# A change to a kernel

A Trainium2 kernel in Tile. Each change is traced through the code before it is run; then its result is given, and at the end why.

## The kernel

This version passes the check below. Parts that the changes do not touch are left out, as marked.

~~~python
import math
from contextlib import ExitStack
import concourse.bass as bass
import concourse.tile as tile
from concourse import mybir
from concourse.masks import make_causal_mask, make_identity
from concourse._compat import with_exitstack
F32 = mybir.dt.float32
U8 = mybir.dt.uint8
U32 = mybir.dt.uint32
AF = mybir.ActivationFunctionType
ALU = mybir.AluOpType
AX = mybir.AxisListType
PSUM = bass.MemoryType.PSUM
P = 128
B, T, C = 8, 256, 256
H = 16
ROPE, NOPE, DH, VH = 64, 32, 96, 32
QL, KVL = 96, 32
KEEP = 64
HG, NHG = 4, 4
KX = T + KEEP
N0 = P + KEEP
RMS_EPS = 1e-6
LN_EPS = 1e-5
XH = 16
FILL = 1e8
E, HID = 8, 1024
NHC = HID // P
NEG = -1e30
LOWEST = -3.4028234663852886e38
QSCALE = 1.0 / math.sqrt(DH)
AHEAD = 4
ENGINES = {
# ... lines 35 to 40 left out
def free_size(ap):
    return math.prod(ap.shape[1:])
class Op:
    def __init__(self, engine, us, outs, ins, issue, lag=0.0, size=0):
        self.engine, self.us, self.issue, self.lag, self.size = engine, us, issue, lag, size
        self.writes = [k for x in outs for k in Op.blocks(x)]
        self.reads = [k for x in ins for k in Op.blocks(x)]
    @staticmethod
    def blocks(ap):
        if ap.space not in ON_CHIP:
            return []
        row = ap.ap[0][0]
        lo = ap.offset % row if row else 0
        hi = lo + sum(step * (n - 1) for step, n in ap.ap[1:])
        name = ap.tensor.name
        if ap.space == PSUM:
            return [(name, PSUM)]
        return [(name, b) for b in range(lo // 512, hi // 512 + 1)]
ON_CHIP = (bass.MemoryType.SB, PSUM)
class Issuer:
    def __init__(self, name, engine, cost):
        self.name, self.engine, self.cost = name, engine, cost
    def __getattr__(self, kind):
        def make(*args, **kw):
            given = list(args) + list(kw.values())
            aps = [x for x in given if isinstance(x, bass.AP)]
            outs = [kw["out"]] if "out" in kw else [args[0]]
            if kw.get("accum_out") is not None:
                outs.append(kw["accum_out"])
            ins = [x for x in aps if all(x is not y for y in outs)]
            us = self.cost(kind, max(free_size(x) for x in aps), kw)
            return Op(self.name, us, outs, ins, lambda: getattr(self.engine, kind)(*args, **kw))
        return make
def dve_us(kind, n, kw):
    return {"bn_stats": 0.43, "bn_aggr": 0.2, "reciprocal": 0.2 + 0.005 * n}.get(kind, 0.15 + 0.00106 * n)
def act_us(kind, n, kw):
    if kind == "copy":
        return 0.17 + 0.00083 * n
    return 0.29 + 0.0008 * n + (0.22 if kw.get("accum_out") is not None else 0.0)
def pool_us(kind, n, kw):
    if kind == "tensor_tensor":
        return 1.0 if n <= 4 else 0.2 + 0.00166 * n
    return 0.2 + (0.004 if kind == "tensor_scalar" else 0.0012) * n
class Machine:
    def __init__(self):
        self.free = dict.fromkeys(("PE", "DVE", "ACT", "POOL", "SP"), 0.0)
        self.written, self.used, self.touched = {}, {}, {}
        self.slots, self.tag, self.pending, self.given = {}, {}, {}, {}
        self.transfers = 0.0
        self.reserved = {}
        self.urgent = None
        self.threads = []
    def pool(self, pool, bufs):
        def tile_(shape, tag, name, dtype=F32):
            key = (id(pool), tag)
            if key not in self.slots:
                self.slots[key] = [0.0] * bufs
            t = pool.tile(shape, dtype, tag=tag, name=name, bufs=bufs)
            self.tag[t.tensor.name] = self.pending[t.tensor.name] = key
            return t
        return tile_
    def release(self, *tiles):
        for t in tiles:
            name = t.tensor.name
            self.slots[self.tag[name]].append(self.touched[name])
    def claim(self, *tiles):
        names = [t.tensor.name for t in tiles]
        def take():
            keys = [self.pending[n] for n in names]
            short = [k for k in keys if len(self.slots[k]) - self.reserved.get(k, 0) < keys.count(k)]
            for k in short:
                self.reserved[k] = self.reserved.get(k, 0) + 1
            if short:
                return False
            for n in names:
                self.take(n)
            return True
        return take
    def take(self, name):
        slots = self.slots[self.pending.pop(name)]
        self.given[name] = min(slots)
        slots.remove(min(slots))
    def start(self, op):
        t = self.free[op.engine]
        for name, b in op.reads:
            if (name, b) not in self.written:
                return math.inf
            eng, at = self.written[name, b]
            t = max(t, at + (0.0 if eng == op.engine else 0.15))
            if b == PSUM and (name, b) in self.used:
                eng, at = self.used[name, b]
                t = max(t, at + (0.0 if eng == op.engine else 0.1))
        for name, b in op.writes:
            if name in self.pending:
                slots = self.slots[self.pending[name]]
                if len(slots) <= self.reserved.get(self.pending[name], 0):
                    return math.inf
                t = max(t, min(slots) + 0.1)
            else:
                t = max(t, self.given.get(name, -1.0) + 0.1)
            eng, at = self.used.get((name, b), ("", 0.0))
            t = max(t, at + (0.0 if eng == op.engine else 0.1))
            eng, at = self.written.get((name, b), ("", 0.0))
            t = max(t, at + (0.0 if eng == op.engine else 0.15))
        return t
    def commit(self, op, t):
        for name, _ in op.writes:
            if name in self.pending:
                self.take(name)
        op.issue()
        end = self.free[op.engine] = t + op.us
        if op.size:
            self.transfers = max(self.transfers, end) + op.size / 250e3
            end = self.transfers + 2.0
        end += op.lag
        for k in op.reads:
            self.used[k] = (op.engine, max(end, self.used.get(k, ("", 0.0))[1]))
            self.touched[k[0]] = max(end, self.touched.get(k[0], 0.0))
        for k in op.writes:
            self.written[k] = (op.engine, end)
            self.touched[k[0]] = max(end, self.touched.get(k[0], 0.0))
    def thread(self, rank, gen):
        self.threads.append([rank, gen, None])
    def run(self):
        threads = self.threads
        def advance(th):
            th[2] = next(th[1], None)
            if th[2] is None:
                threads.remove(th)
# ... lines 170 to 205 left out
def decoder_layer(ctx: ExitStack, tc: tile.TileContext, a: dict, out: bass.AP):
# ... lines 207 to 209 left out
    V = Issuer("DVE", nc.vector, dve_us)
    A = Issuer("ACT", nc.scalar, act_us)
    G = Issuer("POOL", nc.gpsimd, pool_us)
    def dma(out, in_, queue="SP"):
        engine = {"SP": nc.sync, "ACT": nc.scalar}[queue]
        on_chip = out if out.space in ON_CHIP else in_
        outs = [out] if on_chip is out else []
        ins = [in_] if on_chip is in_ else []
        size = math.prod(on_chip.shape) * (1 if on_chip.dtype == U8 else 4)
        return Op(queue, 0.5, outs, ins, lambda: engine.dma_start(out=out, in_=in_), size=size)
    def mm(out, lhsT, rhs, start=True, stop=True, share=1):
        us = 2 * 0.00084 * max(free_size(rhs), free_size(lhsT)) / share
        return Op(
            "PE",
            us,
            [out],
            [lhsT, rhs],
            lambda: nc.tensor.matmul(out, lhsT, rhs, start=start, stop=stop, skip_group_check=share > 1),
            lag=0.17,
        )
    def tr(out, in_):
        n = in_.shape[0]
        return Op("PE", 0.11, [out], [in_], lambda: nc.tensor.transpose(out, in_, ident[:n, :n]), lag=0.17)
    def group(ops, extra=0.0):
        op = Op("PE", sum(o.us for o in ops) + extra, [], [], lambda: [o.issue() for o in ops], lag=0.17)
        op.writes = list(dict.fromkeys(k for o in ops for k in o.writes))
        op.reads = list(dict.fromkeys(k for o in ops for k in o.reads))
        return op
    def copied(dst, src):
        return V.tensor_copy(dst, src), A.copy(dst, src)
    const = ctx.enter_context(tc.tile_pool(name="const", bufs=1))
    sb = ctx.enter_context(tc.tile_pool(name="sb", bufs=1))
    ps = ctx.enter_context(tc.tile_pool(name="ps", bufs=1, space=PSUM))
    small = ctx.enter_context(tc.tile_pool(name="small", bufs=4))
    one, two, three, eight = (m.pool(sb, n) for n in (1, 2, 3, 8))
    mtile_ = m.pool(ps, 8)
    m.urgent = (id(ps), "m")
    def mtile(shape, name):
        return mtile_(shape, "m", name)
    def fixed(name, shape, dtype=F32):
        return const.tile(shape, dtype, tag=name, name=name)
    def tiny(name, shape, dtype=F32, bufs=2):
        return small.tile(shape, dtype, tag=name, name=name, bufs=bufs)
    done = set()
    def seen(*key):
        return lambda: (key if len(key) > 1 else key[0]) in done
    ident = fixed("ident", [P, P])
    make_identity(nc, ident)
# ... lines 258 to 262 left out
    nc.vector.memset(nhalf, -0.5)
    iota = fixed("iota", [P, KEEP])
    nc.gpsimd.iota(
        iota, pattern=[[1, KEEP]], base=0, channel_multiplier=0, allow_small_or_imprecise_dtypes=True
    )
    for t in (ident, causal, nhalf, iota):
        for k in Op.blocks(t[:]):
            m.written[k] = ("", 0.0)
    def kp(x):
        return x.rearrange("(k p) c -> p k c", p=P)
    wgi = fixed("wgi", [P, 2, 4])
    wA = fixed("wA", [P, 2, QL + KVL])
    gcol = fixed("gcol", [P, 1])
    wkr = fixed("wkr", [P, 2, ROPE])
    tab = fixed("tab", [P, 2, T])
    wvs = fixed("wvs", [P, 2, H * VH])
    wvw = fixed("wvw", [P, 2, H * VH])
    wq = fixed("wq", [P, 1, NHG, 3, HG * 32])
    wkw = fixed("wkw", [P, 2, NHG, 3, HG * 32])
    wks = fixed("wks", [P, 2, NHG, 3, HG * 32])
    wkv = fixed("wkv", [64, 2, 2, P])
    gkv = fixed("gkv", [64, 1])
    wkr4 = fixed("wkr4", [P, 4, HG, 32])
    wo = fixed("wo", [P, 4, C])
    xWq = fixed("xWq", [P, 2, 512])
    xWk = fixed("xWk", [P, 2, 512])
    xWv = fixed("xWv", [P, 2, C])
    xb = fixed("xb", [P, 9])
    bv = fixed("bv", [P, C])
    bo = fixed("bo", [P, C])
    wr = fixed("wr", [P, 2, E])
    br = fixed("br", [P, E])
    b1 = fixed("b1", [P, E * NHC])
    b2 = fixed("b2", [E, C])
    qb = fixed("qb", [P, 4])
    vs = fixed("vs", [P, 2, H * VH])
    vx = fixed("vx", [P, 2, H, 32])
    wos = fixed("wos", [P, 2, C])
    def setup():
        yield dma(wgi, kp(a["w_gi"]))
        yield from load_sequence(0)
        yield dma(wA, kp(a["w_lora"]))
        yield dma(wkr, kp(a["w_krope"]))
        for j in range(HG):
            yield dma(tab[bass.ts(j, 32)], a["rope"][0:32, 1])
        done.add("tab")
        yield dma(gcol, a["g_norm"])
        for n in range(2):
            yield dma(gkv[bass.ts(n, 32)], a["g_norm"][QL:P])
        done.add("inputs")
        yield seen("staged", 0)
        up = a["w_up"][QL:P, 0 : 2 * H * VH].rearrange("r (v g n c) -> n v r g c", v=2, n=2, c=P)
        for n in range(2):
            for v in range(2):
                yield dma(wkv[bass.ts(n, 32), :, v], up[n, v])
        done.add("latent weights")
        yield dma(wvw, kp(a["w_winv"]))
        yield dma(wvs, kp(a["w_selv"]))
        done.add("setup")
    def zeros():
        yield G.memset(vs[KEEP:P, 0], 0.0)
        yield G.memset(vs[0:KEEP, 1], 0.0)
        yield V.tensor_scalar(
            wkr4,
            wkr.rearrange("p k (i r) -> p (k i) r", r=32).unsqueeze(2).to_broadcast([P, 4, HG, 32]),
            1.0 / H,
            None,
            ALU.mult,
        )
        yield seen("heads", 0, 0)
        yield G.memset(vx, 0.0)
        yield dma(wo, a["w_proj"].rearrange("(g p) c -> p g c", p=P))
        yield dma(xWk, kp(a["xWk"]))
        yield dma(xb, a["xb"])
        yield dma(xWv, kp(a["xWv"]))
        yield dma(bv, a["bv"].partition_broadcast(P))
        done.add("ctx weights")
        yield dma(xWq, kp(a["xWq"]))
        yield dma(bo, a["bo"].partition_broadcast(P))
        rows = a["xWo"].rearrange("(g i j d) c -> j i d g c", i=2, j=4, d=XH)
        for j in range(4):
            for i in range(2):
                yield dma(wos[bass.ds(32 * j + XH * i, XH)], rows[j, i])
        yield V.tensor_scalar(qb, xb[:, 0:4], 0.25, None, ALU.mult)
        done.add("query weights")
        yield dma(wr, kp(a["Wr"]))
        yield dma(br, a["br"].partition_broadcast(P))
        yield dma(b1, a["b1"])
        yield dma(b2, a["b2"])
        done.add("router weights")
    def rearrange(g):
        todo = (
            (wq, a["w_up"][0:QL], QL, 1, lambda o, i: V.tensor_scalar(o, i, QSCALE, None, ALU.mult)),
            (wkw, a["w_wink"], P, 2, A.copy),
            (wks, a["w_selk"], P, 2, G.tensor_copy),
        )
        staged = []
        yield seen("staged", g - 1) if g else seen("inputs")
        if g:
            yield seen("setup")
        for w, src, rows, k, _ in todo:
            t = three([P, 2, HG * DH], ("w1", "w2")[g % 2], "stage")
            staged.append(t)
            yield dma(t[0:rows, 0:k], src[:, bass.ts(g, HG * DH)].rearrange("(k p) c -> p k c", p=rows))
        done.add(("staged", g))
        for t, (w, src, rows, k, copy) in zip(staged, todo):
            for i in range(k):
                yield copy(
                    w[0:rows, i, g].rearrange("p i (h r) -> p i h r", h=HG),
                    t[0:rows, i].rearrange("p (h i r) -> p i h r", i=3, r=32),
                )
            m.release(t)
        done.add(("parts", g))
    xTs, xrs, cTs, w1s, w2s = {}, {}, {}, {}, {}
    def load_sequence(s):
        xTs[s] = t = three([P, 2, T], "xT", "xT")
        yield dma(t, kp(a["xT"][:, bass.ts(s, T)]))
        xrs[s] = t = three([P, 2, C], "xr", "xr")
        yield dma(t, a["x"][bass.ts(s, T), :].rearrange("(t p) c -> p t c", p=P))
        done.add(("x", s))
    def load_x():
        yield seen("heads", 0, 1)
        for s in range(1, B):
            yield from load_sequence(s)
    def load_c():
        yield seen("heads", 0, 0)
        for s in range(B):
            t = one([P, 2, T], "cT", "cT")
            yield dma(t, kp(a["ctxT"][:, bass.ts(s, T)]))
            cTs[s] = t
    def load_w(kept, tag, shape, source):
        yield seen("parts", NHG - 1)
        for n in range(B * E * 2):
            t = three(shape, tag, tag)
            yield dma(t, source(n // 2 % E, n % 2))
            kept[n] = t
    def rsqrt(dst, src, n):
        return G.tensor_tensor(dst, src, nhalf[:, :n], ALU.pow)
    def layernorm(xr):
        mv = tiny("mv", [P, 2, 2], bufs=3)
        rstd = tiny("rstd", [P, 2], bufs=3)
        for i in range(2):
            st = tiny("st", [P, 6], bufs=3)
            yield V.bn_stats(st, xr[:, i, :])
            yield V.bn_aggr(mv[:, i, :], st)
        var = tiny("var", [P, 2], bufs=3)
        yield V.tensor_scalar(var, mv[:, :, 1], LN_EPS, None, ALU.add)
        yield rsqrt(rstd, var, 2)
        for i in range(2):
            yield V.tensor_scalar(
                xr[:, i], xr[:, i], mv[:, i, 0:1], rstd[:, i : i + 1], ALU.subtract, ALU.mult
            )
    def transpose_rows(xT, xr):
        pt = mtile([P, 2, T], "ptx")
        yield group([tr(pt[:, k, bass.ts(i, P)], xr[:, i, bass.ts(k, P)]) for k in range(2) for i in range(2)])
        yield copied(xT, pt)
        m.release(pt)
    def turn(dst, src, n):
        yield seen("tab")
        full = two([P, 2, 2, T], "turn", "turn")
# ... lines 423 to 429 left out
        def like(d, x):
            return x if len(d.shape) == 2 else x.rearrange("p (c t) -> p c t", c=2)
# ... lines 432 to 434 left out
    def window(k, i):
        first = k[:, i, 0:P]
        return bass.AP(first.tensor, first.offset, [first.ap[0], [N0, 2], first.ap[1]])
    def strided(t, lo, step, count, n):
        first = t[..., lo : lo + n]
        return bass.AP(first.tensor, first.offset, [*first.ap[:-1], [step, count], first.ap[-1]])
    def weigh(t, f):
        for _ in range(len(t.shape) - len(f.shape)):
            f = f.unsqueeze(len(f.shape))
        return G.tensor_tensor(t, t, f.to_broadcast(list(t.shape)), ALU.mult)
    pro = {}
    def selection(s, d):
        xT, xr = xTs[s], xrs[s]
        sc = one([1, T], "sc", "sc")
# ... lines 449 to 476 left out
        yield group(
            [
                mm(pg[:, k, :], xr[:, i, bass.ts(k, P)], hot[:, i, :], i == 0, i == 1)
                for k in range(2)
                for i in range(2)
            ]
        )
        m.release(hot)
        yield V.tensor_copy(selT, pg.unsqueeze(2).to_broadcast([P, 2, 2, KEEP]))
        m.release(pg)
        d["selT"] = selT
        done.add(("selected", s))
        if s:
            yield seen("products", s - 1, NHG - 1)
        pv = mtile([P, H * VH], "pvs")
        yield group(
            [mm(pv, selT[:, k].rearrange("p i s -> p (i s)"), wvs[:, k, :], k == 0, k == 1) for k in range(2)]
        )
        for i in range(2):
            yield copied(vs[bass.ts(i, KEEP), i], pv[bass.ts(i, KEEP)])
        m.release(pv)
        done.add(("selected values", s))
    def latents(s, d):
        xT = xTs[s]
        lat = two([P, 2, P], "turn", "lat")
        yield m.claim(lat)
        pl = mtile([P, 2, P], "pl")
        yield group([mm(pl[:, i, :], xT[:, k, bass.ts(i, P)], wA[:, k, :], k == 0, k == 1) for i in range(2) for k in range(2)])
        yield copied(lat, pl)
        m.release(pl)
        sq = two([P, 2, P], "turn", "sq")
        yield G.tensor_tensor(sq, lat, lat, ALU.mult)
        ms = tiny("ms", [P, 2, 2])
        rs = tiny("rs", [P, 2, 2])
        parts = ((0, QL), (QL, P))
        for w, (lo, hi) in enumerate(parts):
            yield V.tensor_reduce(ms[:, w, :], sq[:, :, lo:hi], AX.X, ALU.add)
        m.release(sq)
        for w, (lo, hi) in enumerate(parts):
            yield V.tensor_scalar(ms[:, w, :], ms[:, w, :], 1.0 / (hi - lo), RMS_EPS, ALU.mult, ALU.add)
        yield rsqrt(rs.rearrange("p a b -> p (a b)"), ms.rearrange("p a b -> p (a b)"), 4)
        lT = one([P, T], "lT", "lT")
        lk = one([64, T], "lk", "lk")
        yield m.claim(lT, lk)
        yield seen("inputs")
        twice = two([P, 2, 2, 32], "turn", "twice")
        yield V.tensor_tensor(
            lat[:, :, 0:QL], lat[:, :, 0:QL], rs[:, 0, :].unsqueeze(2).to_broadcast([P, 2, QL]), ALU.mult
        )
        yield V.tensor_tensor(
            twice,
            lat[:, :, QL:P].unsqueeze(2).to_broadcast([P, 2, 2, 32]),
            rs[:, 1, :].unsqueeze(2).unsqueeze(3).to_broadcast([P, 2, 2, 32]),
            ALU.mult,
        )
        plt = mtile([P, 2, T], "plt")
        yield group([tr(plt[0:QL, 0, bass.ts(i, P)], lat[:, i, 0:QL]) for i in range(2)])
        yield group([tr(plt[0:64, 1, bass.ts(i, P)], twice[:, i].rearrange("p n c -> p (n c)")) for i in range(2)])
        m.release(lat, twice)
        yield V.tensor_scalar(lT[0:QL], plt[0:QL, 0], gcol[0:QL], None, ALU.mult)
        yield V.tensor_scalar(lk, plt[0:64, 1], gkv, None, ALU.mult)
        m.release(plt)
        d["lT"], d["lk"] = lT, lk
        done.add(("latent", s))
        lx = one([P, 2, T], "lx", "lx")
        yield m.claim(lx)
        pk = mtile([P, 2, T], "pkr")
        for i in range(2):
            yield group(
                [
                    mm(pk[:, i], wkr4[:, 2 * k + i].rearrange("p h r -> p (h r)"), xT[:, k, :], k == 0, k == 1)
                    for k in range(2)
                ]
            )
        yield from turn([lx[:, 0], lx[:, 1]], pk, T)
        m.release(pk)
        d["lx"] = lx
        done.add(("shared", s))
# ... lines 555 to 567 left out
        yield A.activation(gate, gate, AF.Exp, scale=1.0 / T, accum_out=gm[:, 1:2])
# ... lines 569 to 572 left out
    def each(rank, make):
        def gen():
            for s in range(B):
                yield rank + AHEAD * s
                yield seen("x", s)
                yield from make(s, pro.setdefault(s, {}))
        m.thread(rank, gen())
# ... lines 580 to 594 left out
                pq = mtile([P, 2, T], "pq")
# ... lines 596 to 626 left out
                pv = mtile([P, 2, P], "pv")
# ... lines 628 to 639 left out
    def latent_pairs(name):
        for s in range(B):
            yield 2 + AHEAD * s
            d = pro.setdefault(s, {})
            for g in range(2):
# ... lines 645 to 665 left out
                if name != "kn" and g == 1:
                    yield seen("kn", s, 1)
                    m.release(lk)
    def scores(h, d, g, st, which):
        spans = ((0, N0), (N0, N0 + P)) if which == 0 else ((0, P), (P, T))
        ops = []
        for qt, (lo, n) in enumerate(spans):
            for i in range(3):
                for j in range(HG):
# ... lines 675 to 677 left out
                    else:
                        key = d["kn", g // 2][rows, g % 2, 0:n] if i == 2 else d["lx"][rows, i, 0:n]
                    ops.append(
                        mm(st[j][:, lo : lo + n], h["q"][rows, i, bass.ts(qt, P)], key, i == 0, i == 2, share=4)
                    )
        return group(ops, 0.1)
    def first():
        for s in range(B):
            yield 2 + AHEAD * s
            d = pro.setdefault(s, {})
            for g in range(NHG):
                yield seen("heads", s, g)
                h = heads[s, g]
                for which, name in enumerate(("pr", "pl")):
                    if which:
                        yield seen("shared", s)
                        yield seen("kn", s, g // 2)
                    t = three([P, HG, 4 - which, P], "p", name)
                    yield m.claim(t)
                    st = [mtile([P, 2 * T], "s") for _ in range(HG)]
                    yield m.claim(*st)
                    yield scores(h, d, g, st, which)
                    if which:
                        m.release(h["q"])
                        if g % 2:
                            m.release(d["kn", g // 2])
                        if g == NHG - 1:
                            m.release(d["lx"])
                    else:
                        m.release(h["kx"])
                    for j in range(HG):
                        yield V.tensor_tensor(t[:, j, 0:3], strided(st[j], 0, P if which else N0, 3, P), causal, ALU.add)
                        if not which:
                            yield copied(t[:, j, 3].rearrange("p (q k) -> p q k", q=2), strided(st[j], P, N0, 2, KEEP))
                        m.release(st[j])
                    h[name] = t
# ... lines 714 to 754 left out
    def turned(h, name, srcs):
        n = len(srcs)
        t = one([P, HG, n, P], "pt", name)
        yield m.claim(t)
        for j in range(HG):
            pt = mtile([P, n, P], "pt")
            yield group([tr(pt[:, c, :], x[:, j]) for c, x in enumerate(srcs)])
            yield copied(t[:, j], pt)
            m.release(pt)
        h[name] = t
    def products():
        for s in range(B):
            yield 3 + AHEAD * s
            oT = None
            for g in range(NHG):
                yield seen("weighed", "pr", s, g)
                yield seen("weighed", "pl", s, g)
                yield seen("selected values", s)
                yield seen("values", s, g)
                yield seen("vl", s, g // 2)
                vl = pro[s]["vl", g // 2][:, g % 2].rearrange("p (i c) -> p i c", i=2)
                if g == 0:
                    oT = two([P, NHG, T], "oT", "oT")
                    yield m.claim(oT)
                yield lambda: not lock
                lock.append(1)
                h = heads[s, g]
                yield from turned(h, "pa", [h["pr"][:, :, c] for c in range(4)])
                m.release(h["pr"])
                o = mtile([P, T], "o")
                def times(blocks, first, last):
                    ops = []
                    for n, (lo, hi, v, src, c) in enumerate(blocks):
                        for j in reversed(range(HG)):
                            ops.append(
                                mm(
                                    o[bass.ts(j, 32), lo:hi],
                                    v(j),
                                    src[:, j, c : c + (hi - lo) // P].rearrange("p c t -> p (c t)"),
                                    first and n == 0,
                                    last and n == len(blocks) - 1,
                                    share=4,
                                )
                            )
                    return group(ops, 0.3)
                yield times(
                    (
                        (0, T, lambda j: h["vw"][:, 0, bass.ts(j, VH)], h["pa"], 0),
                        (P, T, lambda j: h["vw"][:, 1, bass.ts(j, VH)], h["pa"], 2),
                        (0, P, lambda j: vs[:, 0, bass.ts(HG * g + j, VH)], h["pa"], 3),
                        (P, T, lambda j: vs[:, 1, bass.ts(HG * g + j, VH)], h["pa"], 3),
                    ),
                    True,
                    False,
                )
                m.release(h["pa"])
                yield from turned(h, "pb", [h["pl"][:, :, c] for c in (2, 0, 1)])
                m.release(h["pl"])
                yield times(
                    (
                        (P, T, lambda j: vl[:, 1, bass.ts(j, VH)], h["pb"], 0),
                        (0, T, lambda j: vl[:, 0, bass.ts(j, VH)], h["pb"], 1),
                    ),
                    False,
                    True,
                )
                m.release(h["pb"], h["vw"])
                if g % 2:
                    m.release(pro[s]["vl", g // 2])
# ... lines 824 to 827 left out
            pro[s]["oT"] = oT
    def projected(s, oT, w):
        xr = xrs[s]
        for i in range(2):
            py = mtile([P, C], "pyo")
            n = w.shape[1]
            yield group([mm(py, oT[:, g, bass.ts(i, P)], w[:, g, :], g == 0, g == n - 1) for g in range(n)])
            yield V.tensor_tensor(xr[:, i, :], py, xr[:, i, :], ALU.add)
            m.release(py)
        m.release(oT)
    def between():
        for s in range(B):
            yield 1 + AHEAD * s
            yield seen("products", s, NHG - 1)
            yield lambda: "oT" in pro[s]
            yield from projected(s, pro[s]["oT"], wo)
            yield from layernorm(xrs[s])
            yield from transpose_rows(xTs[s], xrs[s])
            done.add(("middle", s))
    xa = {}
    def context():
        for s in range(B):
# ... lines 850 to 860 left out
            for g0 in (0, 2):
                pk = mtile([P, 2, T], "xpk")
                for i in range(2):
                    yield group([mm(pk[:, i], xWk[:, k, bass.ts(g0 + i, P)], cT[:, k, :], k == 0, k == 1) for k in range(2)])
                for i in range(2):
                    g = g0 + i
                    yield V.scalar_tensor_tensor(kx[:, g, :], pk[:, i], xb[:, 4 + g : 5 + g], keep, ALU.add, ALU.mult)
                m.release(pk)
            m.release(keep)
            d["kx"] = kx
            if s:
                yield seen("x products", s - 1, NHG - 1)
            pv = mtile([P, 2, C], "xpv")
            for i in range(2):
                yield group([mm(pv[:, i], cT[:, k, bass.ts(i, P)], xWv[:, k, :], k == 0, k == 1) for k in range(2)])
            m.release(cT)
            for i in range(2):
                for n in range(2):
                    yield V.tensor_tensor(
                        vx[:, i].rearrange("p (g n j) d -> p g n j d", n=2, j=HG)[:, :, n, :, bass.ts(n, XH)],
                        pv[:, i].rearrange("p (g n j d) -> p g n j d", n=2, j=HG, d=XH)[:, :, n],
                        bv.rearrange("p (g n j d) -> p g n j d", n=2, j=HG, d=XH)[:, :, n],
                        ALU.add,
                    )
            m.release(pv)
            done.add(("context", s))
    def second():
        for s in range(B):
            yield 1 + AHEAD * s
            yield seen("middle", s)
            yield seen("query weights")
            d, xT, xr = xa.setdefault(s, {}), xTs[s], xrs[s]
            qx = one([P, 4, T], "qx", "qx")
            yield m.claim(qx)
            for g0 in (0, 2):
                pq = mtile([P, 2, T], "xpq")
                for i in range(2):
                    yield group([mm(pq[:, i], xWq[:, k, bass.ts(g0 + i, P)], xT[:, k, :], k == 0, k == 1) for k in range(2)])
                for i in range(2):
                    g = g0 + i
                    yield (
                        A.activation(qx[:, g, :], pq[:, i], AF.Identity, bias=qb[:, g : g + 1], scale=0.25),
                        V.tensor_scalar(qx[:, g, :], pq[:, i], 0.25, qb[:, g : g + 1], ALU.mult, ALU.add),
                    )
                m.release(pq)
            for i in range(2):
                yield G.tensor_tensor(xr[:, i, :], xr[:, i, :], bo, ALU.add)
            done.add(("bias", s))
            yield seen("context", s)
            kx = d["kx"]
            for g in range(NHG):
                pr = three([P, HG, 2, T], "p", "prx")
                yield m.claim(pr)
                if g:
                    yield seen("read x", s, g - 1)
                st = [mtile([P, 2, T], "sx") for _ in range(HG)]
                yield m.claim(*st)
                yield group(
                    [
                        mm(st[j][:, qt], qx[bass.ts(j, 32), g, bass.ts(qt, P)], kx[bass.ts(j, 32), g, :], share=4)
                        for qt in range(2)
                        for j in range(4)
                    ],
                    0.1,
                )
                d[g] = {"pr": pr, "st": st}
                done.add(("prx", s, g))
            m.release(qx, kx)
    def x_weighing():
        for s in range(B):
            yield 2 + AHEAD * s
            for g in range(NHG):
                yield seen("prx", s, g)
                pr, st = xa[s][g]["pr"], xa[s][g]["st"]
                nm = tiny("nmx", [P, HG, 2])
                sums = tiny("sumsx", [P, HG, 2], bufs=3)
                for j in range(HG):
                    yield V.tensor_reduce(nm[:, j], st[j], AX.X, ALU.max, negate=True)
                for j in range(HG):
                    for qt in range(2):
                        yield A.activation(
                            pr[:, j, qt],
                            st[j][:, qt],
                            AF.Exp,
                            bias=nm[:, j, qt : qt + 1],
                            accum_out=sums[:, j, qt : qt + 1],
                        )
                    m.release(st[j])
                done.add(("read x", s, g))
                yield V.reciprocal(sums, sums)
                for j in range(HG):
                    yield weigh(pr[:, j], sums[:, j])
                done.add(("weighed x", s, g))
    def x_products():
        for s in range(B):
            yield 3 + AHEAD * s
            for g in range(0, NHG, 2):
                yield seen("weighed x", s, g)
                yield seen("weighed x", s, g + 1)
                if g == 0:
                    oT = two([P, 2, T], "oT", "oTx")
                    yield m.claim(oT)
                yield lambda: not lock
                lock.append(1)
                o = mtile([P, T], "ox")
                for n in range(2):
                    pr = xa[s][g + n]["pr"]
                    xt = one([P, HG, 2, T], "pt", "xpt")
                    yield m.claim(xt)
                    for j in range(HG):
                        pt = mtile([P, 2, 2, P], "ptx")
                        yield group(
                            [tr(pt[:, c, qt, :], pr[:, j, qt, bass.ts(c, P)]) for c in range(2) for qt in range(2)]
                        )
                        yield copied(xt[:, j], pt.rearrange("p c q t -> p c (q t)"))
                        m.release(pt)
                    m.release(pr)
                    yield group(
                        [
# ... lines 980 to 992 left out
                    m.release(xt)
                yield copied(oT[:, g // 2, :], o)
                m.release(o)
                lock.pop()
                done.add(("x products", s, g + 1))
            xa[s]["oT"] = oT
            done.add(("x out", s))
    routed = {}
    def after():
        for s in range(B):
            yield 1 + AHEAD * s
            yield seen("x out", s)
            yield seen("bias", s)
            yield from projected(s, xa[s]["oT"], wos)
            xT, xr = xTs[s], xrs[s]
            yield from layernorm(xr)
            yield from transpose_rows(xT, xr)
            yield seen("router weights")
            plg = mtile([P, 2, E], "plg")
            yield group([mm(plg[:, i, :], xT[:, k, bass.ts(i, P)], wr[:, k, :], k == 0, k == 1) for i in range(2) for k in range(2)])
            lg = tiny("lg", [P, 2, E])
            yield V.tensor_tensor(lg, plg, br.unsqueeze(1).to_broadcast([P, 2, E]), ALU.add)
            m.release(plg)
            at = tiny("at", [P, 2, 8], U32)
            for i in range(2):
                m8 = tiny("m8r", [P, 8])
                yield V.max(m8, lg[:, i, :])
                yield V.max_index(at[:, i, :], m8, lg[:, i, :])
            atf = tiny("atf", [P, 2, 2])
            yield V.tensor_copy(atf, at[:, :, 0:2])
            best = tiny("best", [P, 2, 2, E])
            for i in range(2):
                yield V.tensor_tensor(
                    best[:, i],
                    iota[:, 0:E].unsqueeze(1).to_broadcast([P, 2, E]),
                    atf[:, :, i : i + 1].to_broadcast([P, 2, E]),
                    ALU.is_equal,
                )
            yield V.tensor_tensor(best[:, 0], best[:, 0], best[:, 1], ALU.add)
            yield V.tensor_tensor(lg, lg, best[:, 0], ALU.mult)
            rm = tiny("rm", [P, 2])
            yield V.tensor_reduce(rm, lg, AX.X, ALU.max)
            yield V.tensor_tensor(lg, lg, rm.unsqueeze(2).to_broadcast([P, 2, E]), ALU.subtract)
            yield A.activation(lg, lg, AF.Exp)
            rsum = tiny("rsum", [P, 2])
            yield V.tensor_reduce(rsum, lg, AX.X, ALU.add)
            yield V.reciprocal(rsum, rsum)
            rw = tiny("rw", [P, 2, E], bufs=4)
            yield V.tensor_tensor(rw, lg, rsum.unsqueeze(2).to_broadcast([P, 2, E]), ALU.mult)
            rT = one([E, 2, P], "rT", "rT")
            yield m.claim(rT)
            prt = mtile([E, 2, P], "prt")
            yield group([tr(prt[:, i, :], rw[:, i, :]) for i in range(2)])
            yield copied(rT, prt)
            m.release(prt)
            pb = mtile([P, 2, C], "pb")
            yield group([mm(pb[:, i], rT[:, i, :], b2) for i in range(2)])
            m.release(rT)
            for i in range(2):
                yield V.tensor_tensor(xr[:, i, :], pb[:, i], xr[:, i, :], ALU.add)
            m.release(pb)
            routed[s] = rw
            done.add(("routed", s))
    def experts():
        for s in range(B):
            yield seen("routed", s)
            xT, xr, rw = xTs[s], xrs[s], routed[s]
            for e in range(E):
                n0 = (s * E + e) * 2
                hT = []
                for c in range(NHC):
                    n = n0 + c // 4
                    yield lambda: n in w1s
                    ph = mtile([P, T], "ph")
                    yield group([mm(ph, w1s[n][:, k, bass.ts(c % 4, P)], xT[:, k, :], k == 0, k == 1) for k in range(2)])
                    h = eight([P, T], "h", "h")
                    bias = b1[:, e * NHC + c : e * NHC + c + 1]
                    yield (
                        V.tensor_scalar(h, ph, bias, 0.0, ALU.add, ALU.max),
                        A.activation(h, ph, AF.Relu, bias=bias),
                    )
                    m.release(ph)
                    hT.append(h)
                    if c % 4 == 3:
                        m.release(w1s[n])
                for i in range(2):
                    py = mtile([P, C], "py")
                    for half in range(2):
                        n = n0 + half
                        yield lambda: n in w2s
                        yield group(
                            [
                                mm(py, hT[c][:, bass.ts(i, P)], w2s[n][:, c % 4, :], c == 0, c == NHC - 1)
                                for c in range(4 * half, 4 * half + 4)
                            ]
                        )
                        if i == 1:
                            m.release(w2s[n], *hT[4 * half : 4 * half + 4])
                    yield V.scalar_tensor_tensor(xr[:, i, :], py, rw[:, i, e : e + 1], xr[:, i, :], ALU.mult, ALU.add)
                    m.release(py)
            m.release(xT)
            yield from layernorm(xr)
            yield dma(out[bass.ts(s, T), :].rearrange("(t p) c -> p t c", p=P), xr)
            m.release(xr)
    m.thread(0, setup())
    m.thread(0, load_x())
    for g in range(NHG):
        m.thread(1 + g, rearrange(g))
    m.thread(5, zeros())
    m.thread(5, load_c())
    m.thread(6, load_w(w1s, "w1", [P, 2, HID // 2], lambda e, half: kp(a["W1"][e][:, bass.ts(half, HID // 2)])))
    m.thread(
        6,
# ... lines 1106 to 1133 left out
    at = {k[len("L0_attn_") :]: v for k, v in g.items() if k.startswith("L0_attn_")}
# ... lines 1135 to 1145 left out
    def turned_first(w):
        w = w.reshape(C, H, DH)
        return np.concatenate([w[:, :, NOPE:], w[:, :, :NOPE]], axis=2).reshape(C, H * DH)
# ... lines 1149 to 1154 left out
    def slots(w):
        wide = np.zeros((C, H, 32), f32)
        wide[:, :, :XH] = w.T.reshape(C, H, XH)
        return wide.reshape(C, H * 32)
# ... lines 1159 to 1194 left out
def kernel(**inputs):
# ... lines 1196 to 1201 left out
    for name, a in _packed(inputs).items():
        arrays[f"in_{name}"] = a
        args[name] = nc.dram_tensor(
            f"in_{name}", a.shape, _mybir.dt.from_np(a.dtype), kind="ExternalInput"
        ).ap()
    out = nc.dram_tensor("out", (B * T, C), F32, kind="ExternalOutput").ap()
# ... lines 1208 to 1212 left out
~~~

## The check

Each version is built for the chip and then run in the instruction-level simulator with its race detector on. The run must end, and the outputs must be finite and agree with the reference within bounds. A version can fail by a data race, a semaphore race, a deadlock, NaN or inf, wrong values, a read of memory that it has not written, or a refusal by the build. The simulator fills memory that was never written with NaN and refuses most reads of bytes that still belong to an earlier tile. Tile gives a tile its slot at its first write; tiles of one tag take their slots in the order in which the code first writes them, while other ready work may be reordered; a deadlock over slots is found when the kernel is built.

## Change 1, to the kernel above

~~~diff
--- before.py
+++ after.py
@@ -141,7 +141,8 @@
             eng, at = self.used.get((name, b), ("", 0.0))
             t = max(t, at + (0.0 if eng == op.engine else 0.1))
             eng, at = self.written.get((name, b), ("", 0.0))
-            t = max(t, at + (0.0 if eng == op.engine else 0.15))
+            if not (op.size and eng == op.engine):
+                t = max(t, at + (0.0 if eng == op.engine else 0.15))
         return t
     def commit(self, op, t):
         for name, _ in op.writes:
@@ -241,7 +242,7 @@
     sb = ctx.enter_context(tc.tile_pool(name="sb", bufs=1))
     ps = ctx.enter_context(tc.tile_pool(name="ps", bufs=1, space=PSUM))
     small = ctx.enter_context(tc.tile_pool(name="small", bufs=4))
-    one, two, three, eight = (m.pool(sb, n) for n in (1, 2, 3, 8))
+    one, two, three, four, eight = (m.pool(sb, n) for n in (1, 2, 3, 4, 8))
     mtile_ = m.pool(ps, 8)
     m.urgent = (id(ps), "m")
     def mtile(shape, name):
@@ -273,7 +274,6 @@
     wgi = fixed("wgi", [P, 2, 4])
     wA = fixed("wA", [P, 2, QL + KVL])
     gcol = fixed("gcol", [P, 1])
-    wkr = fixed("wkr", [P, 2, ROPE])
     tab = fixed("tab", [P, 2, T])
     wvs = fixed("wvs", [P, 2, H * VH])
     wvw = fixed("wvw", [P, 2, H * VH])
@@ -288,20 +288,21 @@
     xWk = fixed("xWk", [P, 2, 512])
     xWv = fixed("xWv", [P, 2, C])
     xb = fixed("xb", [P, 9])
-    bv = fixed("bv", [P, C])
+    bv = fixed("bv", [P, 2])
     bo = fixed("bo", [P, C])
     wr = fixed("wr", [P, 2, E])
     br = fixed("br", [P, E])
     b1 = fixed("b1", [P, E * NHC])
     b2 = fixed("b2", [E, C])
     qb = fixed("qb", [P, 4])
-    vs = fixed("vs", [P, 2, H * VH])
+    vs = fixed("vs", [P, H * VH])
     vx = fixed("vx", [P, 2, H, 32])
     wos = fixed("wos", [P, 2, C])
     def setup():
         yield dma(wgi, kp(a["w_gi"]))
         yield from load_sequence(0)
         yield dma(wA, kp(a["w_lora"]))
+        wkr = two([P, 2, ROPE], "turn", "wkr")
         yield dma(wkr, kp(a["w_krope"]))
         for j in range(HG):
             yield dma(tab[bass.ts(j, 32)], a["rope"][0:32, 1])
@@ -310,6 +311,14 @@
         for n in range(2):
             yield dma(gkv[bass.ts(n, 32)], a["g_norm"][QL:P])
         done.add("inputs")
+        yield V.tensor_scalar(
+            wkr4,
+            wkr.rearrange("p k (i r) -> p (k i) r", r=32).unsqueeze(2).to_broadcast([P, 4, HG, 32]),
+            1.0 / H,
+            None,
+            ALU.mult,
+        )
+        m.release(wkr)
         yield seen("staged", 0)
         up = a["w_up"][QL:P, 0 : 2 * H * VH].rearrange("r (v g n c) -> n v r g c", v=2, n=2, c=P)
         for n in range(2):
@@ -320,30 +329,29 @@
         yield dma(wvs, kp(a["w_selv"]))
         done.add("setup")
     def zeros():
-        yield G.memset(vs[KEEP:P, 0], 0.0)
-        yield G.memset(vs[0:KEEP, 1], 0.0)
-        yield V.tensor_scalar(
-            wkr4,
-            wkr.rearrange("p k (i r) -> p (k i) r", r=32).unsqueeze(2).to_broadcast([P, 4, HG, 32]),
-            1.0 / H,
-            None,
-            ALU.mult,
-        )
         yield seen("heads", 0, 0)
         yield G.memset(vx, 0.0)
         yield dma(wo, a["w_proj"].rearrange("(g p) c -> p g c", p=P))
         yield dma(xWk, kp(a["xWk"]))
         yield dma(xb, a["xb"])
         yield dma(xWv, kp(a["xWv"]))
-        yield dma(bv, a["bv"].partition_broadcast(P))
         done.add("ctx weights")
         yield dma(xWq, kp(a["xWq"]))
         yield dma(bo, a["bo"].partition_broadcast(P))
+        values = a["bv"].rearrange("(g i j d) -> j i d g", i=2, j=4, d=XH)
         rows = a["xWo"].rearrange("(g i j d) c -> j i d g c", i=2, j=4, d=XH)
         for j in range(4):
             for i in range(2):
                 yield dma(wos[bass.ds(32 * j + XH * i, XH)], rows[j, i])
+                yield dma(bv[bass.ds(32 * j + XH * i, XH)], values[j, i])
         yield V.tensor_scalar(qb, xb[:, 0:4], 0.25, None, ALU.mult)
+        wide = two([P, 2, P], "turn", "wide")
+        yield G.tensor_copy(wide, bv.unsqueeze(2).to_broadcast([P, 2, P]))
+        pb = mtile([P, C], "pbo")
+        yield group([mm(pb, wide[:, g], wos[:, g], g == 0, g == 1) for g in range(2)])
+        m.release(wide)
+        yield V.tensor_tensor(bo, pb, bo, ALU.add)
+        m.release(pb)
         done.add("query weights")
         yield dma(wr, kp(a["Wr"]))
         yield dma(br, a["br"].partition_broadcast(P))
@@ -492,8 +500,7 @@
         yield group(
             [mm(pv, selT[:, k].rearrange("p i s -> p (i s)"), wvs[:, k, :], k == 0, k == 1) for k in range(2)]
         )
-        for i in range(2):
-            yield copied(vs[bass.ts(i, KEEP), i], pv[bass.ts(i, KEEP)])
+        yield copied(vs, pv)
         m.release(pv)
         done.add(("selected values", s))
     def latents(s, d):
@@ -692,7 +699,7 @@
                     if which:
                         yield seen("shared", s)
                         yield seen("kn", s, g // 2)
-                    t = three([P, HG, 4 - which, P], "p", name)
+                    t = four([P, HG, 4 - which, P], "p", name)
                     yield m.claim(t)
                     st = [mtile([P, 2 * T], "s") for _ in range(HG)]
                     yield m.claim(*st)
@@ -774,7 +781,7 @@
                 yield seen("vl", s, g // 2)
                 vl = pro[s]["vl", g // 2][:, g % 2].rearrange("p (i c) -> p i c", i=2)
                 if g == 0:
-                    oT = two([P, NHG, T], "oT", "oT")
+                    oT = one([P, NHG, T], "oT", "oT")
                     yield m.claim(oT)
                 yield lambda: not lock
                 lock.append(1)
@@ -786,11 +793,14 @@
                     ops = []
                     for n, (lo, hi, v, src, c) in enumerate(blocks):
                         for j in reversed(range(HG)):
+                            values = v(j)
+                            rows = values.shape[0]
+                            low = lo // P * KEEP if rows < P else 0
                             ops.append(
                                 mm(
                                     o[bass.ts(j, 32), lo:hi],
-                                    v(j),
-                                    src[:, j, c : c + (hi - lo) // P].rearrange("p c t -> p (c t)"),
+                                    values,
+                                    src[low : low + rows, j, c : c + (hi - lo) // P].rearrange("p c t -> p (c t)"),
                                     first and n == 0,
                                     last and n == len(blocks) - 1,
                                     share=4,
@@ -801,8 +811,8 @@
                     (
                         (0, T, lambda j: h["vw"][:, 0, bass.ts(j, VH)], h["pa"], 0),
                         (P, T, lambda j: h["vw"][:, 1, bass.ts(j, VH)], h["pa"], 2),
-                        (0, P, lambda j: vs[:, 0, bass.ts(HG * g + j, VH)], h["pa"], 3),
-                        (P, T, lambda j: vs[:, 1, bass.ts(HG * g + j, VH)], h["pa"], 3),
+                        (0, P, lambda j: vs[0:KEEP, bass.ts(HG * g + j, VH)], h["pa"], 3),
+                        (P, T, lambda j: vs[KEEP:P, bass.ts(HG * g + j, VH)], h["pa"], 3),
                     ),
                     True,
                     False,
@@ -876,11 +886,9 @@
             m.release(cT)
             for i in range(2):
                 for n in range(2):
-                    yield V.tensor_tensor(
+                    yield copied(
                         vx[:, i].rearrange("p (g n j) d -> p g n j d", n=2, j=HG)[:, :, n, :, bass.ts(n, XH)],
                         pv[:, i].rearrange("p (g n j d) -> p g n j d", n=2, j=HG, d=XH)[:, :, n],
-                        bv.rearrange("p (g n j d) -> p g n j d", n=2, j=HG, d=XH)[:, :, n],
-                        ALU.add,
                     )
             m.release(pv)
             done.add(("context", s))
@@ -890,26 +898,26 @@
             yield seen("middle", s)
             yield seen("query weights")
             d, xT, xr = xa.setdefault(s, {}), xTs[s], xrs[s]
-            qx = one([P, 4, T], "qx", "qx")
-            yield m.claim(qx)
-            for g0 in (0, 2):
-                pq = mtile([P, 2, T], "xpq")
-                for i in range(2):
-                    yield group([mm(pq[:, i], xWq[:, k, bass.ts(g0 + i, P)], xT[:, k, :], k == 0, k == 1) for k in range(2)])
-                for i in range(2):
-                    g = g0 + i
-                    yield (
-                        A.activation(qx[:, g, :], pq[:, i], AF.Identity, bias=qb[:, g : g + 1], scale=0.25),
-                        V.tensor_scalar(qx[:, g, :], pq[:, i], 0.25, qb[:, g : g + 1], ALU.mult, ALU.add),
-                    )
+            def queries(g):
+                qx = two([P, T], "qx", "qx")
+                yield m.claim(qx)
+                pq = mtile([P, T], "xpq")
+                yield group([mm(pq, xWq[:, k, bass.ts(g, P)], xT[:, k, :], k == 0, k == 1) for k in range(2)])
+                yield (
+                    A.activation(qx, pq, AF.Identity, bias=qb[:, g : g + 1], scale=0.25),
+                    V.tensor_scalar(qx, pq, 0.25, qb[:, g : g + 1], ALU.mult, ALU.add),
+                )
                 m.release(pq)
+                d["q", g] = qx
+            for g in range(2):
+                yield from queries(g)
             for i in range(2):
                 yield G.tensor_tensor(xr[:, i, :], xr[:, i, :], bo, ALU.add)
             done.add(("bias", s))
             yield seen("context", s)
             kx = d["kx"]
             for g in range(NHG):
-                pr = three([P, HG, 2, T], "p", "prx")
+                pr = four([P, HG, 2, T], "p", "prx")
                 yield m.claim(pr)
                 if g:
                     yield seen("read x", s, g - 1)
@@ -917,15 +925,18 @@
                 yield m.claim(*st)
                 yield group(
                     [
-                        mm(st[j][:, qt], qx[bass.ts(j, 32), g, bass.ts(qt, P)], kx[bass.ts(j, 32), g, :], share=4)
+                        mm(st[j][:, qt], d["q", g][bass.ts(j, 32), bass.ts(qt, P)], kx[bass.ts(j, 32), g, :], share=4)
                         for qt in range(2)
                         for j in range(4)
                     ],
                     0.1,
                 )
+                m.release(d["q", g])
                 d[g] = {"pr": pr, "st": st}
                 done.add(("prx", s, g))
-            m.release(qx, kx)
+                if g + 2 < NHG:
+                    yield from queries(g + 2)
+            m.release(kx)
     def x_weighing():
         for s in range(B):
             yield 2 + AHEAD * s
@@ -958,7 +969,7 @@
                 yield seen("weighed x", s, g)
                 yield seen("weighed x", s, g + 1)
                 if g == 0:
-                    oT = two([P, 2, T], "oT", "oTx")
+                    oT = one([P, 2, T], "oTx", "oTx")
                     yield m.claim(oT)
                 yield lambda: not lock
                 lock.append(1)
@@ -1007,6 +1018,7 @@
             xT, xr = xTs[s], xrs[s]
             yield from layernorm(xr)
             yield from transpose_rows(xT, xr)
+            done.add(("normed", s))
             yield seen("router weights")
             plg = mtile([P, 2, E], "plg")
             yield group([mm(plg[:, i, :], xT[:, k, bass.ts(i, P)], wr[:, k, :], k == 0, k == 1) for i in range(2) for k in range(2)])
@@ -1039,7 +1051,7 @@
             yield V.reciprocal(rsum, rsum)
             rw = tiny("rw", [P, 2, E], bufs=4)
             yield V.tensor_tensor(rw, lg, rsum.unsqueeze(2).to_broadcast([P, 2, E]), ALU.mult)
-            rT = one([E, 2, P], "rT", "rT")
+            rT = one([E, 2, P], "sc", "rT")
             yield m.claim(rT)
             prt = mtile([E, 2, P], "prt")
             yield group([tr(prt[:, i, :], rw[:, i, :]) for i in range(2)])
@@ -1055,8 +1067,8 @@
             done.add(("routed", s))
     def experts():
         for s in range(B):
-            yield seen("routed", s)
-            xT, xr, rw = xTs[s], xrs[s], routed[s]
+            yield seen("normed", s)
+            xT, xr = xTs[s], xrs[s]
             for e in range(E):
                 n0 = (s * E + e) * 2
                 hT = []
@@ -1088,6 +1100,8 @@
                         )
                         if i == 1:
                             m.release(w2s[n], *hT[4 * half : 4 * half + 4])
+                    yield seen("routed", s)
+                    rw = routed[s]
                     yield V.scalar_tensor_tensor(xr[:, i, :], py, rw[:, i, e : e + 1], xr[:, i, :], ALU.mult, ALU.add)
                     m.release(py)
             m.release(xT)
~~~

### Trace

1. Hunks in order.
- `start`: a DMA no longer follows, in the model, an earlier same-queue DMA write of its block.
- Pool `four`; `wkr` moves from `const` to tag "turn"; `bv` becomes [128, 2]; `vs` becomes [128, 512].
- The `wkr4` product moves to `setup`; the `vs` memsets go.
- `zeros`: new `bv` DMAs, `wide`, `pb`, `bo` updated in place.
- `copied(vs, pv)` whole.
- Tag "p" gets 4 slots; "oT" 1 slot; "oTx" its own tag.
- `times`: 64-row operands into `o`.
- `vx` by `copied`, no bias.
- `qx` per group, 2 slots.
- "normed"; `rT` on tag "sc"; `experts` waits later for "routed".

2. `start`. `Machine` picks the order of `op.issue()`; Tile sets the semaphores from that order. Can a read now be issued before part of its tile is written? `commit` overwrites `written[k]`, and `start` needs only one write per block. `wide` is yielded after all sixteen `wos`/`bv` DMAs in the same thread `zeros`, so issue order covers them, provided a thread issues op by op. `run` is partly left out.

3. `wkr`, `wkr4`. `wkr` is written by its DMA, read by `V.tensor_scalar`, then released. Between the two, `setup` yields only DMAs and no `seen`, so the slot of "turn" always comes back. `wkr4` block 0 holds indices 0..511, the whole free size 4·4·32; `latents` reads it, and `start` returns `math.inf` until it is written. One write covers all of it.

4. The `bv` DMA. `values = a["bv"].rearrange("(g i j d) -> j i d g", i=2, j=4, d=XH)`: 256 = g·128 + i·64 + j·16 + d, so g = 2. `values[j, i]` has shape [16, 2], partition step 1, last dim step 128 elements. The destination `bv[ds(32j+16i, 16)]` is [16, 2]: (0,0) partitions 0–15, (1,1) 48–63, (3,1) 112–127, all 128 covered. Is the access legal? The `wos` source ends in the contiguous `c`; the `bv` source ends in a strided dim, the first such DMA among the printed lines. The Trainium skill, "DMA: Bandwidth & Descriptors", states that a strided last dim lowers to one descriptor per element and advises a contiguous one: 32 descriptors of 4 bytes each here, far below the 65,535 limit. That page calls it slow, not illegal. Whether the builder refuses it is not settled by any printed line; this stays an open risk of refusal. The shape of `a["bv"]` comes from `_packed`, partly left out.

5. Bias folding. `wide[p, g, :] = bv[p, g]`; `pb[m, c]` = Σ over g, p of bv[p, g]·wos[p, g, c]. Partition 32j+16i+d, slice g, is row g·128+i·64+j·16+d for both `rows` and `values`, so `pb` = bv·xWo in every row. `weigh` multiplies by the reciprocal sums, so the weights of a row add to 1 and the bias passes through unchanged. `pb` is 256 fp32 columns, inside one bank, with `start` on g = 0. The add has one PSUM input. `bo` is read in `second` only after `seen("query weights")`, set after the add. GpSimd touches only SBUF. `vx` by `copied`: free dims g=2, j=4, d=16 on both sides, PSUM read by DVE or ACT; the zero halves still come from `G.memset(vx, 0.0)`.

6. `vs` values. `pv` [128, 512] comes from `selT` broadcast over i, so rows 0–63 and 64–127 hold the same selected values; one copy writes every byte of `vs`, so the dropped memsets leave nothing unwritten. In `times`, block (0, P): rows = 64, low = 0, `src[0:64, j, 3:4]`. Block (P, T): low = 1·64 = 64, `src[64:128, j, 3:4]`. `t[:, j, 3]` is laid out (q k), 2×64, so after the transpose rows 0–63 belong to qt 0 and rows 64–127 to qt 1. Both operands start at the same partition, 0 or 64. The arithmetic matches the zero-padded form. The full blocks have rows = 128, low = 0.

7. Row tiles in bank `o`. Order in the first group, j = 3, 2, 1, 0 in each block: block 2 writes `o[32j:32j+32, 0:128]` from array rows 0–63, block 3 writes `o[32j:32j+32, 128:256]` from rows 64–127. `o` is [128, 256] fp32, 1 KiB, one bank. Before the change all matmuls into `o` had 128 rows. Now two different row tiles of one 64-row mode write the same bank, and for each j the same quadrant. The Trainium skill, "PSUM — Partial Sum Buffer", states that different row tiles cannot use one bank at the same time, that software must synchronise them, and that two such writes into one bank × quadrant raise the collision error; disjoint columns do not help. What orders block 2 and block 3? They sit in one `group`, issued back to back on TensorE. Tile gives two TensorE instructions queue order only. The last of block 2 (j = 0, rows 0–63) is directly followed by the first of block 3 (j = 3, rows 64–127), same bank; the same-quadrant pairs lie four instructions apart. The Trainium skill, "TensorE: Matmul & The Clock Gate", states that matmuls in distinct row groups run concurrently, starting about 4 ns apart, so four positions do not separate 128-column matmuls. Does passing code share this? The `share=4` scores in `second` use rows 32j but write `st[j]`, one PSUM tile per j. No line here gives block 3 its own tile or a wait. The conflict is present first at s = 0, g = 0, on every schedule.

8. Slots. `qx`: g = 0, 1 fill both slots; `m.release(d["q", g])` precedes `queries(g + 2)`; g = 2, 3 release with no new claim. Tag "oT": `between` releases it in `projected` without needing `products` of s+1, and the claim comes before the lock. "oTx" is released in `after` likewise. Tag "p": both uses say `four`. `rT` on "sc": one slot shared with `sc`, whose release lies in `selection`, partly left out.

9. `experts`. `ph` reads `xT` after "normed". The first write of `xr` follows `seen("routed", s)`, after the `pb` additions in `after`. While it waits, the thread holds one PSUM slot, `py`, of eight; `after` needs `plg`, `prt`, `pb` one at a time. No cycle shows in the printed lines.

10. Space per partition: added "p" 8192, "qx" 2048, with "oTx" 2048; freed `wkr` 512, `bv` about 992, `vs` 2048, "oT" 4096, `qx` 4096, up to 1024 on "rT". Net growth is under 1 KiB; the total cannot be formed.

11. Weighing. A refusal of the strided `bv` DMA would come first, at build, but is only possible. The values of steps 5 and 6 agree. The unordered row-tile writes into the bank of `o` are fixed by the group's order. The forecast is a PSUM bank conflict in `products`, with a build refusal second.

Verdict before the run: it fails with a data race (chance of passing: 14 in 100).

### Result

The version failed with a data race.

~~~text
PsumBankConflict: PSUM bank conflict (core 0): PE WRITE(o_754) and the earlier PE WRITE(o_754) both use PSUM bank 7, partitions 96-127, and nothing orders them: the earlier instruction is PE instruction #224 and engine PE is only synchronized with PE instructions through #215. PSUM collision: two Tensor Engine matmuls from different row tiles (stationary operands at SBUF partitions 0 and 64, tiling mode 64x32) write the same PSUM bank quadrant (partitions 96-127 and 96-127) without ordering. The PE array runs different row tiles of one tiling mode concurrently; on trn2 this is NRT error 1004 (PSUM_COLLISION) at 4 or more fp32 columns per matmul and silently wrong sums at 1-2 columns.
Prior Instruction I-766 :  PE Matmult out=[dt.float32@o_754_set+24576:[[256, 32], [1, 128]]] in=[dt.float32@pa_728_set+1920:[[2048, 64], [1, 128]], dt.float32@vs_112_set+96:[[512, 64], [1, 32]]] start_tensor_calc=False stop_tensor_calc=False tile_size=(64, 32) tile_position=(0, 96) 
Current Instruction I-770 :  PE Matmult out=[dt.float32@o_754_set+24704:[[256, 32], [1, 128]]] in=[dt.float32@pa_728_set+132992:[[2048, 64], [1, 128]], dt.float32@vs_112_set+32864:[[512, 64], [1, 32]]] start_tensor_calc=False stop_tensor_calc=False tile_size=(64, 32) tile_position=(64, 96) 
~~~

## Trying a fix

Step 7 found it: #224 (I-766) is block 2, j = 3, row tile 0; I-770 is block 3, j = 3, row tile 64; both write `o`, bank 7, partitions 96-127. PE is synchronized only through #215. The repair must put a real cross-engine wait between the two blocks.

~~~diff
--- before.py
+++ after.py
@@ -788,5 +788,4 @@
                 h = heads[s, g]
                 yield from turned(h, "pa", [h["pr"][:, :, c] for c in range(4)])
-                m.release(h["pr"])
                 o = mtile([P, T], "o")
                 def times(blocks, first, last):
@@ -813,5 +812,4 @@
                         (P, T, lambda j: h["vw"][:, 1, bass.ts(j, VH)], h["pa"], 2),
                         (0, P, lambda j: vs[0:KEEP, bass.ts(HG * g + j, VH)], h["pa"], 3),
-                        (P, T, lambda j: vs[KEEP:P, bass.ts(HG * g + j, VH)], h["pa"], 3),
                     ),
                     True,
@@ -819,8 +817,9 @@
                 )
                 m.release(h["pa"])
-                yield from turned(h, "pb", [h["pl"][:, :, c] for c in (2, 0, 1)])
-                m.release(h["pl"])
+                yield from turned(h, "pb", [*[h["pl"][:, :, c] for c in (2, 0, 1)], h["pr"][:, :, 3]])
+                m.release(h["pl"], h["pr"])
                 yield times(
                     (
+                        (P, T, lambda j: vs[KEEP:P, bass.ts(HG * g + j, VH)], h["pb"], 3),
                         (P, T, lambda j: vl[:, 1, bass.ts(j, VH)], h["pb"], 0),
                         (0, T, lambda j: vl[:, 0, bass.ts(j, VH)], h["pb"], 1),
~~~

`pb` reuses the single slot of tag "pt", so its copies wait for every matmul that read `pa`, block 2 included; block 3 now waits for those copies. `pb` grows to four parts, the size `pa` already has, and its PSUM tile still fits one bank. `h["pr"]` stays held until `h["pl"]` is released, with no new claim on "p" between. Remaining risks are the 64-row to 128-row change of mode inside `o`, and a later fault that the first one hid. Chance of passing: 80 in 100.

The patched version passed the check.

The run confirms that the patched lines leave no row-tile conflict that the check finds; the patched version was not run on a chip. The patch cures the fault and keeps the halved `vs`. It gives up the early release of `h["pr"]` and transposes part 3 once more for each head. "The repair must put a real cross-engine wait" is too strong: separate PSUM banks or a single row tile would also do. No other printed place shows the slip.

## Why change 1 failed

The deciding rule is in the message and on the PSUM page that step 7 names: different row tiles of one tiling mode must not write one bank × quadrant unsynchronised. Before the change the same `group` wrote `o`, but every operand there spanned all 128 partitions, so there was one row tile. By both sources a chip would raise error 1004 at 128 columns per matmul (not run on a chip).

The trace in hindsight. The forecast before the first run was right, for the real cause, and step 7 decided it. Step 10 omits `wide` and `wkr` on tag "turn" harmlessly; its sums recount, 12288 bytes added against 11744 freed, net 544 without "rT" and -480 if the tag "rT" frees its 1024, so "under 1 KiB" holds either way. The doubt of step 4 is settled: the strided `bv` DMA built, and the patched version leaves it unchanged. Steps 2 and 8 rested on left-out lines of `run` and `selection`; the patched version passed with those parts of the change in place.

To carry over. When a change cuts matmul operands to fewer than 128 partitions, list each matmul's operand start partition and output bank × quadrant; two row tiles of one tiling mode that write one quadrant of one PSUM bank with no wait between them can collide, even on disjoint columns and with other matmuls between them.
